# A change to a kernel

A Trainium2 kernel in raw Bass. Each change is traced through the code before it is run; then its result is given, and at the end why.

## The inputs

From the reference program:

~~~python
kernel_name = 'mk_prb_d1_jaxref_r4_9d6eb3'
_drawn_inputs = setup_inputs
def setup_inputs(seed: int=0):
    np.random.seed(seed)
    _w = jnp.asarray
    def _L0_attn_setup():
        import jax, jax.numpy as jnp
        import numpy as np
        N_HEAD = 16
        MA_K = 0.02
        LEAKY_SLOPE = 0.02
        NEG_INF = -1000000000.0
        def _heads(t, H):
            B, T, C = t.shape
            return t.reshape(B, T, H, C // H).transpose(0, 2, 1, 3)
        key = jax.random.key(seed)
        k1, k2, k3, k4 = jax.random.split(key, 4)
        B, T, C = (2, 512, 256)
        x = jax.random.normal(k1, (B, T, C), dtype=jnp.float32)
        s = 1.0 / np.sqrt(C)
        W_attn = jax.random.normal(k2, (C, 2 * C), dtype=jnp.float32) * s
        W_k2 = jax.random.normal(k3, (C, C), dtype=jnp.float32) * s
        W_proj = jax.random.normal(k4, (C, C), dtype=jnp.float32) * s
        return {'x': x, 'W_attn': W_attn, 'W_k2': W_k2, 'W_proj': W_proj}
    _L0_attn_in = _L0_attn_setup()
    def _L0_ffn_setup():
        import jax, jax.numpy as jnp
        import numpy as np
        DIM = 256
        def _reference_tuple_inner(x, W_r, W_k, W_v, mu_r, mu_k):
            B, T, C = x.shape
            x_prev = jnp.concatenate([jnp.zeros((B, 1, C), x.dtype), x[:, :-1, :]], axis=1)
            xr = mu_r * x + (1.0 - mu_r) * x_prev
            xk = mu_k * x + (1.0 - mu_k) * x_prev
            r = jax.nn.sigmoid(jnp.einsum('btc,dc->btd', xr, W_r))
            k = jnp.einsum('btc,dc->btd', xk, W_k)
            k_act = jnp.square(jax.nn.relu(k))
            out = r * jnp.einsum('btc,dc->btd', k_act, W_v)
            new_state = x[:, -1, :]
            return (out, new_state)
        key = jax.random.key(seed)
        ks = jax.random.split(key, 6)
        B, T, C = (8, 512, DIM)
        x = jax.random.normal(ks[0], (B, T, C), dtype=jnp.float32)
        s = 1.0 / np.sqrt(C)
        W_r = jax.random.uniform(ks[1], (C, C), jnp.float32, -s, s)
        W_k = jax.random.uniform(ks[2], (C, C), jnp.float32, -s, s)
        W_v = jax.random.uniform(ks[3], (C, C), jnp.float32, -s, s)
        mu_r = jax.random.uniform(ks[4], (C,), jnp.float32)
        mu_k = jax.random.uniform(ks[5], (C,), jnp.float32)
        return {'x': x, 'W_r': W_r, 'W_k': W_k, 'W_v': W_v, 'mu_r': mu_r, 'mu_k': mu_k}
    _L0_ffn_in = _L0_ffn_setup()
    _d = {'L0_attn_x': _L0_attn_in['x'], 'L0_attn_W_attn': _L0_attn_in['W_attn'], 'L0_attn_W_k2': _L0_attn_in['W_k2'], 'L0_attn_W_proj': _L0_attn_in['W_proj'], 'L0_ffn_W_r': _L0_ffn_in['W_r'], 'L0_ffn_W_k': _L0_ffn_in['W_k'], 'L0_ffn_W_v': _L0_ffn_in['W_v'], 'L0_ffn_mu_r': _L0_ffn_in['mu_r'], 'L0_ffn_mu_k': _L0_ffn_in['mu_k']}
    _x0 = _d['L0_attn_x']
    _d['L0_attn_x'] = jax.random.normal(jax.random.fold_in(jax.random.key(seed), 1), (4, 2048, 256), dtype=_x0.dtype)
    del _x0
    return _d
def setup_inputs(seed=0):
    import zlib
    import numpy as np
    out = dict(_drawn_inputs(seed))
    spreads = {}
    factors = {'L0_attn_W_k2': 64.0,
     'L0_ffn_W_r': 8.0,
     'L0_ffn_W_k': 8.0,
     'L0_ffn_W_v': 8.0,
     'L0_ffn_mu_r': 8.0,
     'L0_ffn_mu_k': 8.0,
     'L0_attn_W_attn': 8.0,
     'L0_attn_W_proj': 6.532}
    for name, (base, spread) in spreads.items():
        noise = np.random.default_rng([zlib.crc32(name.encode()), seed]).standard_normal(out[name].shape)
        drawn = base * np.exp(spread * noise) if base else spread * noise
        out[name] = jnp.asarray(drawn.astype(out[name].dtype))
    for name, factor in factors.items():
        out[name] = (out[name] * factor).astype(out[name].dtype)
    return out
~~~

## The kernel

This version passes the check below. Parts that the changes do not touch are left out, as marked.

~~~python
import concourse.bass as bass
from concourse import mybir
from contextlib import ExitStack
FP32 = mybir.dt.float32
BF16 = mybir.dt.bfloat16
ALU = mybir.AluOpType
ACT = mybir.ActivationFunctionType
AX = mybir.AxisListType
B, T, C = 4, 2048, 256
H = 16
D = C // H
P = 128
CB = C // P
CH = 512
NTILE = B * T // P
TPC = CH // P
CPB = T // CH
TPB = T // P
QH = 4
QPB = H // QH
NQ = B * QPB
PAD = 32
NS = 3
SCALE = 1.0 / float(D) ** 0.5
MA_K, SLOPE, EPS = 0.02, 0.02, 1e-5
MASKED = -1.0e30
Q_PARTS = (0, 1, 2, 0, 1, 0)
K_PARTS = (0, 0, 0, 1, 1, 2)
SR = D * len(Q_PARTS)
MR = SR + NS
# ... lines 31 to 47 left out
def project_stage(nc, ap, scr):
    with ExitStack() as ctx:
        def sb(name, shape, dt=FP32):
            return ctx.enter_context(nc.sbuf_tensor(name, shape, dt))
# ... lines 52 to 70 left out
        ident = sb("p_ident", [P, P])
        xn = [sb(f"xn{i}", [P, TPC, C]) for i in range(2)]
        vpad = [sb(f"vpad{i}", [P, TPC, H, PAD]) for i in range(2)]
        xnt = [sb(f"xnt{i}", [P, CB, CH + 1]) for i in range(2)]
        diff = sb("diff", [P, CB, CH])
        xr = sb("xr", [P, CB, CH])
        xk = sb("xk", [P, CB, CH])
        part = sb("part", [P, 4, NS, CH], BF16)
        rest = [sb(f"rest{i}", [P, CH]) for i in range(2)]
        qan = sb("qan", [P, CB, CH])
        ka = sb("ka", [P, TPC, C])
        rgate = sb("rgate", [P, TPC, C])
        apart = sb("apart", [P, 2, CB, NS, CH], BF16)
        arest = [sb(f"arest{i}", [P, CB, CH]) for i in range(2)]
        krelu = sb("krelu", [P, CB, CH])
        kact = sb("kact", [P, CB, CH])
        res = sb("res", [P, TPC, C])
        bank = [ctx.enter_context(nc.psum_tensor(f"pbank{i}", [P, CH], FP32)) for i in range(8)]
# ... lines 89 to 91 left out
        consts = sem("p_consts")
# ... lines 93 to 140 left out
        gate = sem("p_gate")
        NC = B * CPB
        x_rows = ap["x"].rearrange("b (n p) c -> p (b n) c", p=P)
        with nc.Block() as block:
            @block.vector
            def _(dve):
                def statistics(b, some):
# ... lines 148 to 151 left out
                    for j in some:
                        dve.wait_ge(stat_done, START + b * TPB + j + 1)
                        dve.sem_inc(gate, 1)
                        nc.vector.bn_aggr(mv[:, j, :], stats[:, j, :]).then_inc(mv_done, 1)
                def deviation(b):
                    some = at(b * TPB, TPB)
                    dve.wait_ge(mv_done, START + b * TPB + TPB)
                    nc.vector.tensor_scalar(var[:, :], mv[:, :, 1], EPS, None,
                                            ALU.add).then_inc(chain, 1)
# ... lines 161 to 167 left out
                    nc.vector.tensor_scalar(t1[:, :], t2[:, :], -0.5, 1.5, ALU.mult, ALU.add).then_inc(chain, 1)
# ... lines 169 to 172 left out
                def normalise(c, tile0):
                    for j in range(TPC):
# ... lines 175 to 178 left out
                def batch(b, last):
                    for c in range(CPB):
# ... lines 181 to 186 left out
                        else:
                            nc.vector.tensor_copy(cur[:, :, 0:1], prev[:, :, CH:CH + 1]).then_inc(edge_done, 1)
                        dve.wait_ge(edge_done, START + n + 1)
                        nc.vector.tensor_tensor(diff[:, :, :], cur[:, :, 1:CH + 1], cur[:, :, 0:CH],
                                                ALU.subtract).then_inc(diff_done, 1)
                        dve.wait_ge(diff_done, START + n + 1)
                        for use, dst, free in ((1, xk, kt_done), (0, xr, r_done)):
                            dve.wait_ge(free, START + n * 2)
                            for k in range(CB):
                                nc.vector.scalar_tensor_tensor(
                                    out=dst[:, k, :], in0=diff[:, k, :], scalar=mu[:, use, k:k + 1],
                                    in1=cur[:, k, 0:CH], op0=ALU.mult, op1=ALU.add).then_inc(mixed, 1)
                        for m in range(4):
# ... lines 200 to 209 left out
                            if not last:
                                b1 = b + 1
                                if c < CPB - 1:
                                    if c == m == 0:
                                        dve.wait_ge(x_rest_loaded, 16 * (B - 1))
                                    slot, slots = 4 * c + m, 4 * (CPB - 1)
                                    statistics(b1, range(TPB * slot // slots, TPB * (slot + 1) // slots))
                                elif m == 2:
                                    deviation(b1)
                        if not (last and c == CPB - 1):
# ... lines 220 to 222 left out
                            normalise(c + 1, n * TPC + TPC)
# ... lines 224 to 235 left out
                        for u in range(2):
# ... lines 237 to 242 left out
                            nc.vector.tensor_tensor(
                                out, out, x_all[:, at(n * TPC + 2 * u, 2), :].rearrange("p a c -> p (a c)"),
                                ALU.add).then_inc(res_done, 1)
                for c in range(CPB):
                    dve.wait_ge(x_loaded[c], 16)
                    statistics(0, range(TPC * c, TPC * (c + 1)))
# ... lines 249 to 255 left out
            def _(pe):
                def transpose_chunk(c, n):
                    pe.wait_ge(xn_done, START + n * TPC + TPC)
                    pe.wait_ge(relu_done, START + n * 2)
                    for k in range(CB):
                        for j in range(TPC):
                            last = nc.tensor.transpose(bank[k][:, P * j:P * (j + 1)],
                                                       xn[c % 2][:, j, P * k:P * (k + 1)], ident[:, :])
                        last.then_inc(xt_done, 1)
                def batch(b, last_batch):
                    for c in range(CPB):
# ... lines 267 to 269 left out
                        for m in range(4):
                            pe.wait_ge(gate_done if m < 2 else rv_done, START + n * 2)
                            for k in range(CB):
                                last = nc.tensor.matmul(bank[2 + m][:, :], w_attn[:, k, P * m:P * (m + 1)],
                                                        xt[:, k, 1:CH + 1], start=(k == 0), stop=(k == CB - 1))
# ... lines 275 to 300 left out
                        for k in range(CB):
                            for j in range(TPC):
                                last = nc.tensor.transpose(bank[6 + k][:, P * j:P * (j + 1)],
                                                           ka[:, j, P * k:P * (k + 1)], ident[:, :])
# ... lines 305 to 317 left out
                pe.wait_ge(consts, 7)
                for i in range(3):
                    for k in range(CB):
                        for m in range(CB):
                            last = nc.tensor.transpose(bank[CB * i + k][:, P * m:P * (m + 1)],
                                                       w_ffn[i][:, m, P * k:P * (k + 1)], ident[:, :])
# ... lines 324 to 330 left out
            def _(act):
                def copy_xnt(c, n):
                    act.wait_ge(mixed, START + n * 4 - 4)
                    act.wait_ge(edge_done, START + n)
                    for k in range(CB):
                        act.wait_ge(xt_done, START + n * CB + k + 1)
                        nc.scalar.activation(xnt[c % 2][:, k, 1:CH + 1], bank[k][:, :],
# ... lines 338 to 343 left out
                def batch(b, last):
                    for c in range(CPB):
# ... lines 346 to 349 left out
                        for m in range(4):
                            act.wait_ge(qk_done, START + n * 4 + m + 1)
                            nc.scalar.activation(part[:, m, 0, :], bank[2 + m][:, :], ACT.Copy).then_inc(hi_done, 1)
                            if m < CB:
                                nc.scalar.activation(qan[:, m, :], bank[2 + m][:, :], ACT.Copy,
                                                     scale=-SCALE * SLOPE).then_inc(slope_done, 1)
# ... lines 356 to 360 left out
                        for u in range(2):
                            act.wait_ge(k2_done, START + n * 2 + u + 1)
                            nc.scalar.activation(ka[:, 2 * u:2 * u + 2, :].rearrange("p a c -> p (a c)"),
                                                 bank[6 + u][:, :], ACT.Sigmoid,
                                                 scale=MA_K * SCALE).then_inc(ka_done, 1)
# ... lines 366 to 404 left out
                act.wait_ge(consts, 7)
# ... lines 406 to 411 left out
            def _(pool):
                nc.gpsimd.memset(zrow[:, :], 0.0).then_inc(zeroed, 1)
                nc.gpsimd.memset(ident[:, :], 0.0).then_inc(consts, 1)
                nc.gpsimd.memset(eps[:, :], EPS).then_inc(consts, 1)
                for i in range(2):
                    nc.gpsimd.memset(vpad[i][:, :, :, :], 0.0).then_inc(consts, 1)
                pool.wait_ge(consts, 4)
                nc.gpsimd.affine_select(out=ident[:, :], in_=ident[:, :], compare_op=ALU.not_equal, fill=1.0,
                                        base=0, pattern=[[-1, P]], channel_multiplier=1).then_inc(consts, 1)
                for i in range(2):
                    nc.gpsimd.memset(vpad[i][:, :, :, D:D + 1], 1.0).then_inc(consts, 1)
                pool.wait_ge(consts, 7)
                with pool.Fori(0, B) as b:
                    for c in range(CPB):
                        n = b * CPB + c
                        pool.wait_ge(xn_done, START + n * TPC + TPC)
                        pool.wait_ge(v_stored[c % 2], START + (b * 2 + c // 2) * 16 * QPB)
                        pool.sem_inc(gate, 1)
# ... lines 430 to 433 left out
                        for m in range(4):
                            pool.wait_ge(rest_done, START + n * 4 + m + 1)
                            pool.sem_inc(gate, 1)
# ... lines 437 to 441 left out
            def _(sp):
                def rows(dram, n):
                    return dram[at(n * CH, CH), :].rearrange("(j p) c -> p j c", p=P)
                for c in range(CPB):
                    tiles = slice(TPC * c, TPC * (c + 1))
                    sp.dma_start(x_all[:, tiles, :], x_rows[:, tiles, :]).then_inc(x_loaded[c], 16)
                for s in loop_sems:
                    sp.sem_inc(s, START)
# ... lines 450 to 455 left out
                with sp.Fori(0, B) as b:
                    for c in range(CPB):
                        n = b * CPB + c
                        ts = slice(CH * c, CH * (c + 1))
                        sp.wait_ge(xn_done, START + n * TPC + TPC)
# ... lines 461 to 469 left out
                        for m in range(4):
                            sp.wait_ge(low_done, START + n * 4 + m + 1)
                            dst = scr.q if m < 2 else scr.k
                            for half in range(2):
                                sp.dma_start(
                                    dst[at(b * QPB + 2 * (m % 2) + half), :, :, ts].rearrange("a s r t -> (a r) s t"),
                                    part[64 * half:64 * half + 64, m, :, :]).then_inc(part_stored, 16)
                        sp.wait_ge(ka_done, START + n * 2 + 2)
                        sp.dma_start(rows(scr.ka, n), ka[:, :, :]).then_inc(ka_stored, 16)
                        for i, dst in enumerate((scr.qa_part, scr.ka_part)):
                            sp.wait_ge(alow_done, START + n * 2 + i + 1)
                            for m in range(CB):
                                sp.dma_start(dst[at(b), :, P * m:P * (m + 1), ts].rearrange("a s r t -> (a r) s t"),
                                             apart[:, i, m, :, :]).then_inc(apart_stored, 16)
                        sp.wait_ge(res_done, START + n * 2 + 2)
                        sp.dma_start(rows(scr.res, n), res[:, :, :]).then_inc(res_stored, 16)
                sp.wait_ge(tail_stored, 16)
                for i in range(2):
                    sp.wait_ge(xn_stored[i], START + NC // 2 * 16)
                    sp.wait_ge(v_stored[i], START + NC // 2 * 16 * QPB)
                sp.wait_ge(part_stored, START + NC * 16 * 8)
                sp.wait_ge(qan_stored, START + NC * 16)
                sp.wait_ge(apart_stored, START + NC * 16 * 4)
                sp.wait_ge(ka_stored, START + NC * 16)
                sp.wait_ge(res_stored, START + NC * 16)
class MixInputs:
    TILES = 2
    FIRST = 1 + 2 * len(Q_PARTS)
    THEN = 4
    def __init__(self, nc, ctx, scr, b):
        W = self.TILES * P
        def sb(name, shape, dt=FP32):
            return ctx.enter_context(nc.sbuf_tensor(f"{name}{b}", shape, dt))
        self.scr, self.b = scr, b
        self.kst = sb("m_kst", [P, H, W], BF16)
        self.qst = sb("m_qst", [P, H, W], BF16)
        self.yraw = sb("yraw", [P, QPB, W])
        self.vnext = sb("vnext", [P, self.TILES, C])
        self.qa = sb("qa", [P, CB, W])
        self.ka = sb("ka_rows", [P, self.TILES, C])
        self.res = sb("mres", [P, self.TILES, C])
        self.loaded = ctx.enter_context(nc.semaphore(f"parts_loaded{b}"))
        self.rest_loaded = ctx.enter_context(nc.semaphore(f"rest_loaded{b}"))
    def columns(self, r):
        return at(r * (self.TILES * P), self.TILES * P)
    def load(self, sp, r):
        b, scr = self.b, self.scr
        for dst, parts, src in ((self.kst, K_PARTS, scr.ka_part), (self.qst, Q_PARTS, scr.qa_part)):
            for i, part in enumerate(parts):
                sp.dma_start(dst[D * i:D * (i + 1), :, :],
                             src[b, part, :, self.columns(r)].rearrange("(h d) t -> d h t", d=D)
                             ).then_inc(self.loaded, 16)
        sp.dma_start(self.yraw[:, :, :],
                     scr.y[QPB * b:QPB * (b + 1), :, self.columns(r)].rearrange("q p t -> p q t")
                     ).then_inc(self.loaded, 16)
    def load_rest(self, sp, r):
        scr = self.scr
        row = r * (self.TILES * P) + self.b * T
        def tokens(dram, first):
            return dram[at(first, self.TILES * P), :].rearrange("(i p) c -> p i c", p=P)
        sp.dma_start(self.vnext[:, :, :], tokens(scr.xn, row + 1)).then_inc(self.rest_loaded, 16)
        sp.dma_start(self.qa[:, :, :], scr.qa[self.b, :, :, self.columns(r)].rearrange("k p t -> p k t")
                     ).then_inc(self.rest_loaded, 16)
        sp.dma_start(self.ka[:, :, :], tokens(scr.ka, row)).then_inc(self.rest_loaded, 16)
        sp.dma_start(self.res[:, :, :], tokens(scr.res, row)).then_inc(self.rest_loaded, 16)
def attention_stage(nc, ap, scr, ahead, w_proj, w_loaded):
    NK = T // P
    BUFS = 3
    SLOTS = 3
    PAIRS = 3
# ... lines 540 to 545 stand in the diff
    NB = len(blocks)
    EARLY = QH * TPC
    assert BUFS * NU % SLOTS == 0 and BUFS * NB % PAIRS == 0 and (NQ - 1) % BUFS == 0
    def cut(c, j):
        return max(0, P * (j - TPC * c))
    def width(u):
        i, _, seg = u
        return min(CH, P * (i + 1) - CH * seg)
    LAST = NB - TPC - 1
    OVERHEAD = 160
    UNIT_OVERHEAD = 64
    turn_at = LAST + 1
    def spread(some, first, last):
        cost = [sum(CH - cut(*blk) + OVERHEAD for blk in blocks[first:n + 1]) for n in range(first, last + 1)]
        ucost = [sum(width(u) + UNIT_OVERHEAD for u in some[:n + 1]) for n in range(len(some))]
        return [sum(uc * cost[-1] <= ucost[-1] * co for uc in ucost) for co in cost]
    quota = spread(units[EARLY:], 0, LAST)
    early_quota = spread(units[:EARLY], turn_at, NB - 1)
    with ExitStack() as ctx:
        def sb(name, shape, dt=FP32):
            return ctx.enter_context(nc.sbuf_tensor(name, shape, dt))
        def sem(name):
            return ctx.enter_context(nc.semaphore(name))
        qst = [sb(f"qst{i}", [P, QH, T], BF16) for i in range(BUFS)]
        kst = [sb(f"kst{i}", [P, QH, T], BF16) for i in range(BUFS)]
        val = [sb(f"val{i}", [P, NK, QH * PAD]) for i in range(BUFS)]
        prob = [sb(f"prob{i}", [P, 2, CH]) for i in range(2 * PAIRS)]
        yt = [sb(f"yt{i}", [P, CH]) for i in range(2)]
        pmax = sb("pmax", [P, NK * QH, SEGS])
        nmax = sb("nmax", [P, NK * QH])
        nrest = sb("nrest", [P, NK * QH])
        npart = sb("npart", [P, NS, NK * QH], BF16)
# ... lines 578 to 584 stand in the diff
        consts = sem("a_consts")
        ones_done = sem("a_ones")
        loop_sems = []
        def loop_sem(name):
            loop_sems.append(sem(name))
            return loop_sems[-1]
        q_loaded = [loop_sem(f"q_loaded{i}") for i in range(BUFS)]
        v_loaded = [loop_sem(f"v_loaded{i}") for i in range(BUFS)]
        m_loaded = [loop_sem(f"m_loaded{i}") for i in range(BUFS)]
        peak_scored = loop_sem("peak_scored")
        peak_read = loop_sem("peak_read")
        nmax_done = loop_sem("nmax_done")
        scored = loop_sem("scored")
        exp_done = loop_sem("exp_done")
        pv_done = loop_sem("pv_done")
        acc_copied = loop_sem("acc_copied")
        gate = sem("a_gate")
        y_stored = [loop_sem(f"y_stored{i}") for i in range(2)]
        def steps(eng, step):
            R = (NQ - 1) // BUFS
            step(0, 0, True, False)
            with eng.Fori(0, R - 1) as r:
                for s in range(1, BUFS + 1):
                    step(r, s, True, True)
            for s in range(1, BUFS + 1):
                step(R - 1, s, True, True)
            step(R, 1, False, True)
        def has_next(r, s):
            return not isinstance(r, int) or r * BUFS + s < NQ - 1
        def filled(r, s):
            return r + s // BUFS + 1
        with nc.Block() as block:
            @block.sync
            def _(sp):
                def load(n, buf):
                    for i, part in enumerate(Q_PARTS):
                        sp.dma_start(qst[buf][D * i:D * (i + 1), :, :],
                                     scr.q[at(n), part, :, :].rearrange("a (h d) t -> d (a h) t", d=D)
                                     ).then_inc(q_loaded[buf], 16)
                    for i, part in enumerate(K_PARTS):
                        sp.dma_start(kst[buf][D * i:D * (i + 1), :, :],
                                     scr.k[at(n), part, :, :].rearrange("a (h d) t -> d (a h) t", d=D)
                                     ).then_inc(q_loaded[buf], 16)
                    for i in range(VQ):
                        some = slice(NK // VQ * i, NK // VQ * (i + 1))
                        sp.dma_start(val[buf][:, some, :],
                                     scr.v[at(n), :, :].rearrange("a (j p) w -> p (a j) w", p=P)[:, some, :]
                                     ).then_inc(v_loaded[buf], 16)
                def store(n, c):
                    sp.wait_ge(acc_copied, START + (n - 1) * CPB + c + 1)
                    sp.dma_start(scr.y[at(n - 1), :, CH * c:CH * (c + 1)].rearrange("a p t -> (a p) t"),
                                 yt[c % 2][:, :]).then_inc(y_stored[c % 2], 16)
                def rows(n, buf):
                    sp.wait_ge(peak_read, START + n * NU + NU)
                    for i in range(NS):
                        sp.dma_start(qst[buf][SR + i:SR + i + 1, :, :].rearrange("a h (i t) -> a (h i) t", t=P),
                                     mrow[:, i, :]).then_inc(m_loaded[buf], 16)
                def step(r, s, more):
                    n = r * BUFS + s
                    sp.wait_ge(pv_done, START + (n - 1) * NB)
                    if more:
                        load(n + 1, (s + 1) % BUFS)
                    for c in range(CPB - 1):
                        store(n, c)
                    rows(n, s % BUFS)
                    store(n, CPB - 1)
                for s in loop_sems:
                    sp.sem_inc(s, START)
                load(0, 0)
                load(1, 1)
                rows(0, 0)
                with sp.Fori(0, (NQ - 1) // BUFS - 1) as r:
                    for s in range(1, BUFS + 1):
                        step(r, s, True)
                for s in range(1, BUFS + 1):
                    step((NQ - 1) // BUFS - 1, s, s < BUFS)
                ahead.load(sp, 0)
                ahead.load_rest(sp, 0)
                sp.dma_start(w_proj[:, :, :], ap["w_proj"].rearrange("(k p) n -> p k n", p=P)).then_inc(w_loaded, 16)
                for c in range(CPB):
                    store(NQ, c)
                for i in range(2):
                    sp.wait_ge(y_stored[i], START + NQ * CPB // 2 * 16)
            @block.tensor
            def _(pe):
                def peak(r, s, w):
                    n = r * BUFS + s
# ... lines 672 to 684 stand in the diff
                    pe.wait_ge(peak_read, START + n * NU + NU - SLOTS)
                    pe.wait_ge(nmax_done, START + n * 5 + 5)
                    pe.sem_inc(gate, 1)
                    for i in range(NS):
                        last = nc.tensor.transpose(dst[0:NK * QH, P * i:P * (i + 1)], npart[:, i, :], ident[:, :])
                    last.then_inc(peak_scored, 1)
                def scores(r, s, b, half):
                    m = r * BUFS + s - 1
                    c, j = blocks[b]
                    q, k, dst = qst[(s - 1) % BUFS], kst[(s - 1) % BUFS], score[half]
                    t0 = CH * c + cut(c, j)
                    wd = CH - cut(c, j)
                    diag = j >= TPC * c
                    pe.wait_ge(exp_done, START + m * 2 * NB + 2 * b + half - 1)
                    for e in range(2):
                        h = 2 * half + e
                        last = nc.tensor.matmul(dst[:, e, 0:wd], k[0:MR, h, P * j:P * (j + 1)],
                                                q[0:MR, h, t0:t0 + wd], start=True, stop=not diag)
                        if diag:
                            last = nc.tensor.matmul(dst[:, e, 0:P], ident[:, :], mask_kq[:, :],
                                                    start=False, stop=True)
                    last.then_inc(scored, 1)
                def product(r, s, b):
                    m = r * BUFS + s - 1
                    c, j = blocks[b]
                    v = val[(s - 1) % BUFS]
                    wd = CH - cut(c, j)
                    pe.wait_ge(exp_done, START + m * 2 * NB + 2 * b + 2)
                    if j == 0:
                        pe.wait_ge(acc_copied, START + m * CPB + c)
                    for h in range(QH):
                        p = prob[(2 * (NB * (s - 1) + b) + h // 2) % (2 * PAIRS)]
                        last = nc.tensor.matmul(acc[PAD * h:PAD * (h + 1), cut(c, j):CH],
                                                v[:, j, PAD * h:PAD * (h + 1)], p[:, h % 2, 0:wd],
                                                start=(j == 0), stop=(j == TPC * (c + 1) - 1))
                    last.then_inc(pv_done, 1)
                def step(r, s, peaks, main):
                    if not main:
                        pe.wait_ge(consts, 7)
                        pe.wait_ge(q_loaded[s % BUFS], START + 16 * 2 * RQ * filled(r, s))
                        for w in range(len(units)):
                            peak(r, s, w)
                        turn(r, s)
                        for w in range(EARLY):
                            if w == 0:
                                pe.wait_ge(q_loaded[s + 1], START + 16 * 2 * RQ * filled(r, s + 1))
                            peak(r, s + 1, w)
                        return
                    pe.wait_ge(ones_done, BUFS)
                    pe.wait_ge(m_loaded[(s - 1) % BUFS], START + 16 * NS * filled(r, s - 1))
                    pe.wait_ge(v_loaded[(s - 1) % BUFS], START + 16 * VQ * filled(r, s - 1))
                    done, early = EARLY, 0
                    for b in range(NB):
                        todo = []
                        if peaks and b <= LAST:
                            todo = [(s, w) for w in range(done, EARLY + quota[b])]
                            done = EARLY + quota[b]
                        elif peaks and has_next(r, s):
                            if b == turn_at:
                                pe.wait_ge(q_loaded[(s + 1) % BUFS], START + 16 * 2 * RQ * filled(r, s + 1))
                            todo = [(s + 1, w) for w in range(early, early_quota[b - turn_at])]
                            early = early_quota[b - turn_at]
                        gap = [len(todo) // 3 + (len(todo) % 3 > x) for x in range(3)]
                        if b == turn_at:
                            gap = [0, 0, len(todo)]
                        for x in range(3):
                            if x < 2:
                                scores(r, s, b, x)
                            elif b > 0:
                                product(r, s, b - 1)
                            if peaks and b == turn_at and x == 2:
                                turn(r, s)
                            for _ in range(gap[x]):
                                peak(r, *todo.pop(0))
                    product(r, s, NB - 1)
                steps(pe, step)
            @block.gpsimd
            def _(pool):
                nc.gpsimd.memset(ident[:, :], 0.0).then_inc(consts, 1)
                nc.gpsimd.memset(mask_qk[:, :], 0.0).then_inc(consts, 1)
                nc.gpsimd.memset(mask_kq[:, :], 0.0).then_inc(consts, 1)
# ... lines 766 to 772 stand in the diff
                pool.wait_ge(consts, 7)
                for i in range(BUFS):
                    if i:
                        pool.wait_ge(ones_done, i)
                    nc.gpsimd.memset(kst[i][SR:MR, :, :], 1.0).then_inc(ones_done, 1)
            @block.scalar
            def _(act):
                def step(r, s, peaks, main):
                    if not main:
                        return
                    m = r * BUFS + s - 1
                    for b, (c, j) in enumerate(blocks):
                        wd = CH - cut(c, j)
                        act.wait_ge(pv_done, START + m * NB + b - PAIRS + 1)
                        for half in range(2):
                            p = prob[(2 * (NB * (s - 1) + b) + half) % (2 * PAIRS)]
                            act.wait_ge(scored, START + m * 2 * NB + 2 * b + half + 1)
                            nc.scalar.activation(p[:, :, 0:wd], score[half][:, :, 0:wd], ACT.Exp,
                                                 scale=SCALE).then_inc(exp_done, 1)
                        if c and j == 0:
                            copy_sums(m, c - 1, b)
                    copy_sums(m, CPB - 1, NB)
                def copy_sums(m, c, products):
                    act.wait_ge(pv_done, START + m * NB + products)
                    act.wait_ge(y_stored[c % 2], START + (m * (CPB // 2) + c // 2) * 16)
                    nc.scalar.activation(yt[c % 2][:, :], acc[:, :], ACT.Copy).then_inc(acc_copied, 1)
                steps(act, step)
            @block.vector
            def _(dve):
                def reduce(r, s, w):
                    n = r * BUFS + s
                    i, h, seg = units[w]
# ... lines 805 to 813 stand in the diff
                    n = r * BUFS + s
                    for w in range(EARLY if main else 0, len(units)):
                        reduce(r, s, w)
                    dve.wait_ge(peak_read, START + n * NU + NU - 1)
                    nc.vector.tensor_reduce(nmax[:, :], pmax[:, :, :], AX.X, ALU.max, negate=True
                                            ).then_inc(nmax_done, 1)
                    dve.wait_ge(nmax_done, START + n * 5 + 1)
                    nc.vector.tensor_copy(npart[:, 0, :], nmax[:, :]).then_inc(nmax_done, 1)
                    dve.wait_ge(nmax_done, START + n * 5 + 2)
                    nc.vector.tensor_tensor(nrest[:, :], nmax[:, :], npart[:, 0, :], ALU.subtract
                                            ).then_inc(nmax_done, 1)
                    dve.wait_ge(nmax_done, START + n * 5 + 3)
                    nc.vector.tensor_copy(npart[:, 1, :], nrest[:, :]).then_inc(nmax_done, 1)
                    dve.wait_ge(nmax_done, START + n * 5 + 4)
                    nc.vector.tensor_tensor(npart[:, 2, :], nrest[:, :], npart[:, 1, :], ALU.subtract
                                            ).then_inc(nmax_done, 1)
                    dve.wait_ge(peak_scored, START + n * NU + NU)
                    back = (s - 1) % BUFS
                    fills = r + (s - 1) // BUFS + 1
                    dve.wait_ge(m_loaded[back], START + 16 * NS * fills)
                    nc.vector.tensor_copy(mrow[:, :, :].rearrange("p s t -> p (s t)"),
                                          slot[(NU * s + NU - 1) % SLOTS][:, :].bitcast(BF16)[0:NK * QH, 0:NS * P]
                                          ).then_inc(peak_read, 1)
# ... lines 837 to 843 stand in the diff
    TILES = MixInputs.TILES
    NI = TILES * B
    STEPS = TPB // TILES
    OUTS = 4
    GH = P // D
    items = [(2 * half + one, t) for half in range(B // 2) for t in range(TILES) for one in range(2)]
    closes = [t == TILES - 1 for _, t in items]
    FIRST, THEN = MixInputs.FIRST, MixInputs.THEN
    with ExitStack() as ctx:
        def sb(name, shape, dt=FP32):
            return ctx.enter_context(nc.sbuf_tensor(name, shape, dt))
        def sem(name):
            return ctx.enter_context(nc.semaphore(name))
        ident = sb("m_ident", [P, P])
        strict = sb("strict", [P, P])
        own = sb("own", [P, H])
        inputs = [ahead] + [MixInputs(nc, ctx, scr, b) for b in range(1, B)]
        kst, qst = [x.kst for x in inputs], [x.qst for x in inputs]
        yraw, vnext = [x.yraw for x in inputs], [x.vnext for x in inputs]
        qa, ka, res = [x.qa for x in inputs], [x.ka for x in inputs], [x.res for x in inputs]
        state = [sb(f"state{i}", [P, C]) for i in range(B)]
        den = [sb(f"den{i}", [P, H]) for i in range(2)]
        y = [sb(f"y{i}", [P, H, D]) for i in range(2)]
        e = [sb(f"e{i}", [P, H, PAD]) for i in range(2)]
        am = [sb(f"am{i}", [P, QPB, QH, P]) for i in range(2)]
        snew = [sb(f"snew{i}", [P, C]) for i in range(2)]
        y2t = [sb(f"y2t{i}", [P, QPB * P]) for i in range(2)]
        yi = [sb(f"yi{i}", [P, H, D]) for i in range(2)]
        ysum = [sb(f"ysum{i}", [P, H, D]) for i in range(2)]
        ysumt = [sb(f"ysumt{i}", [P, CB, P]) for i in range(2)]
        outt = [sb(f"outt{i}", [P, C]) for i in range(OUTS)]
        abank = [ctx.enter_context(nc.psum_tensor(f"abank{i}", [P, QH, P], FP32)) for i in range(QPB)]
        ybank = ctx.enter_context(nc.psum_tensor("ybank", [P, CH], FP32))
        zbank = ctx.enter_context(nc.psum_tensor("zbank", [P, CH], FP32))
        obank = ctx.enter_context(nc.psum_tensor("obank", [P, QPB, P], FP32))
        kbank = ctx.enter_context(nc.psum_tensor("kbank", [P, CH], FP32))
        consts = sem("m_consts")
        gate = sem("m_gate")
        loop_sems = []
        def loop_sem(name):
            loop_sems.append(sem(name))
            return loop_sems[-1]
        loaded, rest_loaded = [x.loaded for x in inputs], [x.rest_loaded for x in inputs]
        loop_sems += loaded + rest_loaded
        yt_done = loop_sem("m_yt")
        den_done = loop_sem("m_den")
        y_done = loop_sem("m_y")
        e_done = loop_sem("m_e")
        a_done = loop_sem("m_a")
        am_done = loop_sem("m_am")
        i_done = loop_sem("m_i")
        yi_done = loop_sem("m_yi")
        o_done = loop_sem("m_o")
        y2t_done = loop_sem("m_y2t")
        s_done = loop_sem("m_s")
        snew_done = loop_sem("m_snew")
        state_done = loop_sem("m_state")
        z_done = loop_sem("m_z")
        ysum_done = loop_sem("m_ysum")
        w_done = loop_sem("m_w")
        ysumt_done = loop_sem("m_ysumt")
        p_done = loop_sem("m_p")
        out_done = loop_sem("m_out")
        stored = [loop_sem(f"m_stored{i}") for i in range(OUTS)]
        CONSTS = 5 + 4 + B
        with nc.Block() as block:
            @block.sync
            def _(sp):
# ... lines 912 to 918 left out
                def step(r, first, last):
                    for k in range(NI):
                        m = r * NI + k
                        if closes[k] and not last:
                            sp.wait_ge(a_done, START + m * QPB + QPB)
                            sp.sem_inc(gate, 1)
                            sp.wait_ge(yt_done, START + m + 1)
                            sp.sem_inc(gate, 1)
# ... lines 927 to 932 left out
                for s in loop_sems:
                    sp.sem_inc(s, START)
# ... lines 935 to 946 left out
            def _(pe):
# ... lines 948 to 950 left out
                def turn(r, k):
# ... lines 952 to 955 left out
                    for q in range(QPB):
                        last = nc.tensor.transpose(ybank[:, P * q:P * (q + 1)], yraw[b][:, q, span(k)], ident[:, :])
                    last.then_inc(yt_done, 1)
                def inner(r, k):
                    m = r * NI + k
                    pe.wait_ge(loaded[items[k][0]], START + r * (16 * FIRST) + 16 * FIRST)
                    for a in range(QPB):
                        pe.wait_ge(am_done, START + m * QPB - QPB + a + 1)
                        for j in range(QH):
                            last = nc.tensor.matmul(abank[a][:, j, :], kst[items[k][0]][0:SR, QH * a + j, span(k)],
                                                    qst[items[k][0]][0:SR, QH * a + j, span(k)], start=True, stop=True)
# ... lines 967 to 989 left out
                def turn_back(r, k):
# ... lines 991 to 993 left out
                    for q in range(QPB):
                        last = nc.tensor.transpose(zbank[:, P * q:P * (q + 1)], y2t[k % 2][:, P * q:P * (q + 1)],
                                                   ident[:, :])
# ... lines 997 to 1005 left out
                def turn_sum(r, k):
                    m = r * NI + k
                    pe.wait_ge(ysum_done, START + m + 1)
                    for g in range(CB):
                        last = nc.tensor.transpose(
                            zbank[:, P * g:P * (g + 1)],
                            ysum[k % 2][:, GH * g:GH * (g + 1), :].rearrange("p h d -> p (h d)"), ident[:, :])
# ... lines 1013 to 1040 left out
                pe.wait_ge(consts, CONSTS)
# ... lines 1042 to 1051 left out
            def _(pool):
                nc.gpsimd.memset(ident[:, :], 0.0).then_inc(consts, 1)
                nc.gpsimd.memset(strict[:, :], 1.0).then_inc(consts, 1)
                nc.gpsimd.memset(own[:, :], 1.0).then_inc(consts, 1)
                for i in range(2):
                    nc.gpsimd.memset(e[i][:, :, :], 0.0).then_inc(consts, 1)
                pool.wait_ge(consts, 5)
                nc.gpsimd.affine_select(out=ident[:, :], in_=ident[:, :], compare_op=ALU.not_equal, fill=1.0,
                                        base=0, pattern=[[-1, P]], channel_multiplier=1).then_inc(consts, 1)
                nc.gpsimd.affine_select(out=strict[:, :], in_=strict[:, :], compare_op=ALU.is_gt, fill=0.0,
                                        base=0, pattern=[[1, P]], channel_multiplier=-1).then_inc(consts, 1)
                rows = own[:, :].rearrange("p (g h) -> p g h", g=CB)
                nc.gpsimd.affine_select(out=rows, in_=rows, compare_op=ALU.is_ge, fill=0.0,
                                        base=0, pattern=[[0, CB], [-D, GH]], channel_multiplier=1).then_inc(consts, 1)
                pool.wait_ge(consts, 8)
                nc.gpsimd.affine_select(out=rows, in_=rows, compare_op=ALU.is_ge, fill=0.0,
                                        base=D - 1, pattern=[[0, CB], [D, GH]],
                                        channel_multiplier=-1).then_inc(consts, 1)
                for b in range(B):
                    nc.gpsimd.memset(state[b][:, :], 0.0).then_inc(consts, 1)
# ... lines 1072 to 1079 left out
                def keep(r, k):
# ... lines 1081 to 1083 left out
                    nc.gpsimd.tensor_tensor(state[items[k][0]][:, :], state[items[k][0]][:, :], snew[k % 2][:, :],
                                            ALU.add).then_inc(state_done, 1)
                pool.wait_ge(consts, CONSTS)
# ... lines 1087 to 1119 left out
            def _(dve):
                def attention(r, k):
                    m = r * NI + k
                    dve.wait_ge(yt_done, START + m + 1)
                    sums = ybank[:, :].rearrange("p (h w) -> p h w", w=PAD)
                    nc.vector.reciprocal(den[k % 2][:, :], sums[:, :, D]).then_inc(den_done, 1)
# ... lines 1126 to 1128 left out
                    nc.vector.tensor_tensor(y[k % 2][:, :, :], sums[:, :, 0:D],
# ... lines 1130 to 1139 left out
                def carried(r, k):
# ... lines 1141 to 1144 left out
                    nc.vector.tensor_tensor(yi[k % 2][:, :, :], kbank[:, 0:C].rearrange("p (h d) -> p h d", d=D),
                                            y[k % 2][:, :, :], ALU.add).then_inc(yi_done, 1)
                def total(r, k):
# ... lines 1148 to 1151 left out
                    nc.vector.tensor_tensor(ysum[k % 2][:, :, :],
                                            zbank[:, :].rearrange("p (h w) -> p h w", w=PAD)[:, :, 0:D],
                                            yi[k % 2][:, :, :], ALU.add).then_inc(ysum_done, 1)
                def own_blocks(r, k):
# ... lines 1156 to 1158 left out
                    nc.vector.tensor_tensor(snew[k % 2][:, :].rearrange("p (h d) -> p h d", d=D),
                                            kbank[:, C:2 * C].rearrange("p (h d) -> p h d", d=D),
                                            own[:, :].unsqueeze(2).to_broadcast([P, H, D]),
                                            ALU.mult).then_inc(snew_done, 1)
                def finish(r, k):
# ... lines 1164 to 1166 left out
                    nc.vector.tensor_tensor(outt[k % OUTS][:, :], ybank[:, 0:C], res[items[k][0]][:, items[k][1], :],
                                            ALU.add).then_inc(out_done, 1)
# ... lines 1169 to 1182 left out
                dve.wait_ge(consts, CONSTS)
# ... lines 1184 to 1215 left out
    for i, (shape, dtype) in enumerate(_OUTS):
# ... lines 1217 to 1222 left out
~~~

## The check

Each version is built for the chip and then run in the instruction-level simulator with its race detector on. The run must end, and the outputs must be finite and agree with the reference within bounds. A version can fail by a data race, a semaphore race, a deadlock, NaN or inf, wrong values, a read of memory that it has not written, or a refusal by the build. The simulator fills memory that was never written with NaN and refuses most reads of bytes that still belong to an earlier tile. The race detector takes semaphore waits and drains, with what follows from them, as order. Queue order serves between TensorE's matmuls and transposes, except in the row-tile case below; on another engine it does not order a compute instruction's write after an earlier compute instruction's read, whatever the distance. It also counts as data races, when nothing orders them, two engines on one PSUM bank and 32-partition quadrant, reads included; two matmuls from different row tiles of one tiling mode into one bank and quadrant; and two Pool instructions in which different Q7 cores both read or both write the same 16 partitions, the cores being counted from each operand's start partition. A wait on an engine's compute instruction covers its earlier compute instructions. Most reads of SBUF or PSUM bytes last written under another tensor's name are refused, padding included.

## Change 1, to the kernel above

~~~diff
--- before.py
+++ after.py
@@ -540,6 +540,7 @@
     RQ = 6
     VQ = 2
     SEGS = CPB
+    LOWEST = -3.0e38
     units = [(i, h, seg) for i in range(NK) for h in range(QH) for seg in range(i // TPC + 1)]
     NU = len(units) + 1
     blocks = [(c, j) for c in range(CPB) for j in range(TPC * (c + 1))]
@@ -578,7 +579,8 @@
         mrow = sb("mrow", [NK * QH, NS, P], BF16)
         ident = sb("a_ident", [P, P], BF16)
         mask_kq = sb("mask_kq", [P, P], BF16)
-        mask_qk = sb("mask_qk", [P, P], BF16)
+        mask_qk = sb("mask_qk", [P, CH])
+        sums = [sb(f"sums{i}", [P, CH], BF16) for i in range(SLOTS)]
         score = [ctx.enter_context(nc.psum_tensor(f"score{i}", [P, 2, CH], FP32)) for i in range(2)]
         acc = ctx.enter_context(nc.psum_tensor("acc", [P, CH], FP32))
         slot = [ctx.enter_context(nc.psum_tensor(f"slot{i}", [P, CH], FP32)) for i in range(SLOTS)]
@@ -672,13 +674,10 @@
                     buf, dst = s % BUFS, slot[(NU * s + w) % SLOTS]
                     i, h, seg = units[w]
                     wd = width(units[w])
-                    diag = seg == i // TPC
                     pe.wait_ge(peak_read, START + n * NU + w - SLOTS + 1)
-                    last = nc.tensor.matmul(dst[:, 0:wd], qst[buf][0:SR, h, P * i:P * (i + 1)],
-                                            kst[buf][0:SR, h, CH * seg:CH * seg + wd], start=True, stop=not diag)
-                    if diag:
-                        last = nc.tensor.matmul(dst[:, wd - P:wd], ident[:, :], mask_qk[:, :], start=False, stop=True)
-                    last.then_inc(peak_scored, 1)
+                    nc.tensor.matmul(dst[:, 0:wd], qst[buf][0:SR, h, P * i:P * (i + 1)],
+                                     kst[buf][0:SR, h, CH * seg:CH * seg + wd], start=True, stop=True
+                                     ).then_inc(peak_scored, 1)
                 def turn(r, s):
                     n = r * BUFS + s
                     dst = slot[(NU * s + NU - 1) % SLOTS][:, :].bitcast(BF16)
@@ -766,7 +765,8 @@
                 pool.wait_ge(consts, 4)
                 nc.gpsimd.affine_select(out=ident[:, :], in_=ident[:, :], compare_op=ALU.not_equal, fill=1.0,
                                         base=0, pattern=[[-1, P]], channel_multiplier=1).then_inc(consts, 1)
-                nc.gpsimd.affine_select(out=mask_qk[:, :], in_=mask_qk[:, :], compare_op=ALU.is_ge, fill=MASKED,
+                own = mask_qk[:, CH - P:CH]
+                nc.gpsimd.affine_select(out=own, in_=own, compare_op=ALU.is_ge, fill=MASKED,
                                         base=0, pattern=[[-1, P]], channel_multiplier=1).then_inc(consts, 1)
                 nc.gpsimd.affine_select(out=mask_kq[:, :], in_=mask_kq[:, :], compare_op=ALU.is_ge, fill=MASKED,
                                         base=0, pattern=[[1, P]], channel_multiplier=-1).then_inc(consts, 1)
@@ -805,9 +805,15 @@
                     dve.wait_ge(peak_scored, START + n * NU + w + 1)
                     if w == 0:
                         dve.wait_ge(nmax_done, START + n * 5)
-                    nc.vector.tensor_reduce(pmax[:, NK * h + i, seg:seg + 1],
-                                            slot[(NU * s + w) % SLOTS][:, 0:width(units[w])], AX.X,
-                                            ALU.max).then_inc(peak_read, 1)
+                    wd = width(units[w])
+                    src, dst = slot[(NU * s + w) % SLOTS][:, 0:wd], pmax[:, NK * h + i, seg:seg + 1]
+                    if seg == i // TPC:
+                        dve.sem_inc(gate, 1)
+                        nc.vector.tensor_tensor_reduce(out=sums[(NU * s + w) % SLOTS][:, 0:wd], in0=src, in1=mask_qk[:, CH - wd:CH],
+                                                       scale=1.0, scalar=LOWEST, op0=ALU.add, op1=ALU.max,
+                                                       accum_out=dst).then_inc(peak_read, 1)
+                    else:
+                        nc.vector.tensor_reduce(dst, src, AX.X, ALU.max).then_inc(peak_read, 1)
                 def step(r, s, peaks, main):
                     if not peaks:
                         return
@@ -837,7 +843,7 @@
                     if has_next(r, s):
                         for w in range(EARLY):
                             reduce(r, s + 1, w)
-                nc.vector.memset(pmax[:, :, :], -3.0e38).then_inc(consts, 1)
+                nc.vector.memset(pmax[:, :, :], LOWEST).then_inc(consts, 1)
                 dve.wait_ge(consts, 7)
                 steps(dve, step)
 def mix_stage(nc, ap, scr, ahead, w_proj, w_loaded):
~~~

### Trace

1. Hunks in order.
 - 540: adds the constant `LOWEST = -3.0e38`.
 - 578: `mask_qk` goes from `[P, P]` BF16 to `[P, CH]` FP32. Three BF16 buffers `sums0..2` of `[P, CH]` are added.
 - 672, `peak`: the diagonal mask matmul goes. One matmul remains with `start=True, stop=True`, and it increments `peak_scored` itself.
 - 766, Pool: `affine_select` now works on `own = mask_qk[:, CH - P:CH]`.
 - 805, `reduce`: diagonal units do `dve.sem_inc(gate, 1)` and then `tensor_tensor_reduce` from `slot` and `mask_qk` into `sums` and one `pmax` column. Other units keep `tensor_reduce`.
 - 837: the memset of `pmax` uses the named constant.

2. Space. `mask_qk` grows from 256 to 2048 bytes per partition, and `sums` adds 3 × 1024, so growth is 4864 bytes.
 - Stage: `qst` and `kst` 98304, `val` 24576, `prob` 24576, `yt` 4096, `pmax` 1024, `nmax`/`nrest`/`npart`/`mrow` 1664, `ident` and `mask_kq` 512, `mask_qk` 2048, `sums` 3072. Sum: 159872.
 - The early mix inputs add 28672 and `w_proj` 2048, giving 190592.
 - The Trainium skill gives about 208 KiB (212992) usable. Some 22000 bytes remain, so the space holds. PSUM is unchanged: `score` 4 banks, `acc` 1, `slot` 3.

3. Who writes the wide mask before it is read? `nc.gpsimd.memset(mask_qk[:, :], 0.0)` covers all 512 columns under its new shape. The three Pool memsets plus the DVE memset of `pmax` make `consts` 4, and `pool.wait_ge(consts, 4)` stands before the selects. Three selects bring it to 7. DVE does `dve.wait_ge(consts, 7)` before `steps(dve, step)`, so every mask read follows both memset and select. The counts are unchanged.

4. Is the mask aligned with the scores? For a diagonal unit `seg == i // TPC`, so `wd = P * (i % 4 + 1)`.
 - i=0: wd 128, mask columns 384:512, all of them the triangular block.
 - i=2, seg 0: wd 384, mask 128:512. The first 256 columns are zeros and the last 128 the triangle.
 - i=15, seg 3: wd 512, the whole mask.
 The diagonal block always ends the unit, which is where the old matmul added it (`wd - P:wd`). The select keeps p − j ≥ 0 with query on the partition and key on the column, as before. A non-diagonal unit has wd 512 and wholly earlier keys, so it needs no mask.

5. The PE side. The removed matmul carried no wait of its own. `pe.wait_ge(peak_read, START + n * NU + w - SLOTS + 1)` stays. The increment now sits on the sole matmul, one per unit as before. Its `start=True` clears the bank's bits and the output overwrites, and with `stop=True` no partial group stays open. `ident` is still used by `turn` and `scores`, and `mask_qk` is no longer read by PE.

6. Are writes to the same `sums` buffer unordered on DVE? NU = 4·4·(1+2+3+4)+1 = 161. The index is `(NU * s + w) % SLOTS`, the same as for `slot`, and NU·n + w counts continuously because BUFS·NU is a multiple of 3.
 - First trip, n=0: w=0, 1, 2 write buffers 0, 1, 2. Unit w=3 returns to buffer 0. DVE waits for `peak_scored` ≥ START+4. PE gave the fourth increment after `peak_read` ≥ START+1, that is, after reduce 0 finished.
 - Middle: a diagonal w waits for PE's peak w, which waited until reduce w−3 had completed. Every older writer of that buffer is covered likewise.
 - Boundary: n=1, w=0 has global number 161. Its peak needs `peak_read` ≥ START+159, so number 158, the previous user of that residue, is done. Number 160 is the turn, whose copy touches no `sums`.
 - Last: n=15 follows the same formula with `has_next` false. Nothing reads `sums`, so no write-after-read arises.
 The three copies are all ordered by the slot handshake.

7. `pmax` columns. Each unit writes its own column. `nmax` reads after `peak_read` ≥ START + n·NU + NU − 1, which is all 160 units. The next head group's overwrite follows `dve.wait_ge(nmax_done, START + n * 5)` at w == 0, and all five increments include the reduction that read `pmax`. The initial memset is behind `consts` 7. Segments after the diagonal stay at `LOWEST` and never win.

8. The order of wait and consumer. The `dve.sem_inc(gate, 1)` stands after the waits and before the reduce, as `dve.wait_ge(...)`, `dve.sem_inc(gate, 1)` does in `statistics`. An earlier wait holds the later DVE instruction too. At w=0 two waits precede it, like the two before PE's `gate` increment in `turn`. `gate` now has PE and DVE as incrementers. Could a wait be met by either? No printed line waits on `gate`, so no count is consumed, and it is not in `loop_sems`.

9. Legality of the new instruction. The Trainium skill says that a VectorE instruction may take at most one tensor input from PSUM; here `slot` is PSUM and `mask_qk` is SBUF, both FP32 and both from partition 0. Both outputs are SBUF. `accum_out` is an FP32 `[P, 1]` column. Would the BF16 `out` meet a low-precision check? The accumulation is a max into FP32 and `sums` is discarded, so there is no low-precision sum. The Trainium skill does not state the builder's check for this instruction, and that remains a residual risk.

10. Bank conflicts. DVE reads `slot[x]` only after `peak_scored`, and PE rewrites it only after `peak_read`, which the accumulating instruction now increments. PE's neighbouring peaks use the other two slots, which are separate 2 KiB banks.

11. Values. Score + (−1e30) is finite in FP32 and in BF16. The seed −3e38 is below every score, so the max over at least one unmasked key is finite. If the maximum were taken after BF16 rounding, the shift would change slightly, but numerator and denominator both use the same shift from `mrow`, so the quotient keeps. With projections scaled by 8 and `SCALE` 0.25, such a rounding would move the exponent by order one, far from overflow. `mask_kq` still masks the real scores in `scores`.

12. Weighing. No race, miscount or uninitialised read follows from the printed lines. The riskiest new access is the repeated write of `sums` on DVE, and `pe.wait_ge(peak_read, START + n * NU + w - SLOTS + 1)` followed by DVE's `peak_scored` wait closes it. What remains open is whether the builder accepts the fused reduce with a BF16 `out`. The forecast is a pass.

Verdict before the run: it passes the check (chance of passing: 79 in 100).

### Result

The version passed the check.

## Why change 1 passed

A near version failed with a data race:

~~~text
RaceCondition: Single-core race (core 0)
WRITE(masked) without proper synchronization with prior op WRITE(masked) which is DVE instruction #558, but this WRITE is only synchronized with DVE instructions through #557.
Prior Instruction I-13406 : DVE TENSOR_TENSOR_REDUCE_ADD_MAX out=[dt.bfloat16@masked_set:[[512, 128], [1, 128]], dt.float32@pmax_set:[[256, 128], [1, 1]]] in=[dt.float32@slot0_set:[[512, 128], [1, 128]], dt.float32@mask_qk_set+384:[[512, 128], [1, 128]], -300000000000000000000000000000000000000, 1] isa_opcode=174 verify=True op_name=TENSOR_TENSOR_REDUCE_ADD_MAX rd1_en=True subdim=0 shape=CustomDveShape.TTSS imm2=0.0 row=1 perf_max=0 stateful=False 
[cut]
~~~

From that version to this one:

~~~diff
--- before.py
+++ after.py
@@ -581,5 +581,5 @@
         mask_kq = sb("mask_kq", [P, P], BF16)
         mask_qk = sb("mask_qk", [P, CH])
-        masked = sb("masked", [P, CH], BF16)
+        sums = [sb(f"sums{i}", [P, CH], BF16) for i in range(SLOTS)]
         score = [ctx.enter_context(nc.psum_tensor(f"score{i}", [P, 2, CH], FP32)) for i in range(2)]
         acc = ctx.enter_context(nc.psum_tensor("acc", [P, CH], FP32))
@@ -810,5 +810,5 @@
                     if seg == i // TPC:
                         dve.sem_inc(gate, 1)
-                        nc.vector.tensor_tensor_reduce(out=masked[:, 0:wd], in0=src, in1=mask_qk[:, CH - wd:CH],
+                        nc.vector.tensor_tensor_reduce(out=sums[(NU * s + w) % SLOTS][:, 0:wd], in0=src, in1=mask_qk[:, CH - wd:CH],
                                                        scale=1.0, scalar=LOWEST, op0=ALU.add, op1=ALU.max,
                                                        accum_out=dst).then_inc(peak_read, 1)
~~~

The weakest place is the unread product that each diagonal unit writes. Reduces of neighbouring units follow one another on the vector queue with no direct wait. PE issues peak w after `pe.wait_ge(peak_read, START + n * NU + w - SLOTS + 1)`, so DVE's wait on `peak_scored` proves only that reduce w−3 and earlier have finished; w−1 and w−2 are not covered. `sums[(NU * s + w) % SLOTS]` returns to a buffer no sooner than three numbers later, the turn counted (only diagonal units write), so its previous writer is one of the covered ones.

The near version wrote one buffer, `masked`, from every diagonal unit. Its message names a `WRITE(masked)` after DVE instruction #558, with the later write synchronized only through #557. The prior operands (`slot0_set`, `mask_qk_set+384`, `pmax_set` with no offset) fit unit 0 of a head group; the later write is likely unit 1, for which PE's wait asks for no finished reduce of that group, only for those of the group before. The differing lines change only this buffer.

The deciding rule is the checker's, as stated: order comes from waits and drains and what follows from them, and vector queue order is not enough here. Nothing reads `masked`, so the order of these writes could not change a result on a chip (not run).

The trace in hindsight. The forecast was right. Step 6 decided it: it asked whether writes to one `sums` buffer are unordered and closed it with the three-slot handshake. Recounted: NU = 161; unit 3 needs `peak_read` of START+1; number 161 needs START+159, so 158, the previous user of its residue, has finished. Step 2's 4864, 159872 and 190592 bytes also recount. The pass settles step 9's doubt about a BF16 `out` beside an FP32 `accum_out`: the build accepts it. Step 11's talk of rounding before the maximum is a guess; the pass shows only that the values agree within bounds. Step 8 on `gate` rests on printed lines, some of the file being left out.

To carry over. When a fused vector reduction gains a throwaway output, count how many units back the handshake proves finished, and check that the scratch buffer is not reused sooner, even if nothing reads it.
